# A change to a kernel

A Trainium2 kernel in raw Bass. Each change is traced through the code before it is run; then its result is given, and at the end why.

## The inputs

From the reference program:

~~~python
kernel_name = 'mk_xattn_ffn_d1_seqx_r4_acd5a2'
~~~

The reference program's inputs, by name, type and shape:

~~~text
x: float32 [16, 256, 256]
ctx_1024: float32 [16, 256, 256]
L0_xattn_Wq: float32 [256, 256]
L0_xattn_Wk: float32 [256, 256]
L0_xattn_Wv: float32 [256, 256]
L0_xattn_Wo: float32 [256, 256]
L0_ffn_gate_w: float32 [2, 256]
L0_ffn_w1: float32 [2, 256, 1024]
L0_ffn_b1: float32 [2, 1024]
L0_ffn_w2: float32 [2, 1024, 256]
L0_ffn_b2: float32 [2, 256]
L0_ffn_sw1: float32 [256, 1024]
L0_ffn_sb1: float32 [1024]
L0_ffn_sw2: float32 [1024, 256]
L0_ffn_sb2: float32 [256]
~~~

## The kernel

This version passes the check below. Parts that the changes do not touch are left out, as marked.

~~~python
from contextlib import ExitStack
import concourse.bass as bass
from concourse import mybir
ALU = mybir.AluOpType
ACT = mybir.ActivationFunctionType
AX_X = mybir.AxisListType.X
F32 = mybir.dt.float32
F32R = mybir.dt.float32r
BF16 = mybir.dt.bfloat16
I32 = mybir.dt.int32
P = 128
BATCH, SEQ, D = 16, 256, 256
HEADS, HD = 16, 16
PAIRS = HEADS // 2
BLOCK = 64
NBLK = SEQ // BLOCK
HIDDEN = 1024
EXPERTS = 3
DC = D // P
TT = SEQ // P
HT = HIDDEN // P
UNITS = HT // 2
CHUNK = 2 * P
TILE = TT * P
YCOLS = D + 4
QUEUE = BATCH * SEQ + TILE
QROWS = 2 * QUEUE
SKIPPED = 1 << 20
FIRST_LEFT, SECOND_LEFT = BATCH, BATCH + 1
PLACE_STEPS, CHOOSE_STEPS = 5, 7
EPS = 1e-5
QSCALE = HD ** -0.5
HROW = 64
SLOTS3 = 3 * HD
ROWS = SLOTS3 + 2 * NBLK
DOUBLES = PAIRS * TT // 2
VISITS = DOUBLES // 2
S_JOBS = [("s", j) for j in range(2 * DOUBLES) if j // 2 % 2 == 0]
ST_JOBS = [("st", j) for j in range(HEADS)]
NEXT_JOBS = [("xT", 0), ("k", 0), ("q", 0), ("v", 0)] + S_JOBS[:2]
# ... lines 41 to 53 stand in the diff
    "st": ("exp_done", HEADS), "at": ("at_lo", 1), "wo": ("x1_done", 1),
    "x2T": ("x2_lo", DC), "xr": ("xr_lo", 1), "rk": ("ranked", 1),
}
PROJ_ORDER = (1, 0, 2, 3)
W1_PIECES = EXPERTS * DC * HIDDEN // 512
W2_PIECES = EXPERTS * HT // 2
EARLY_PIECES = 4
STAGES, LATE_STAGES = 7, 3
SLOTS = [n % STAGES for n in range(2 * STAGES)]
SLOTS += [n % LATE_STAGES for n in range(W1_PIECES + W2_PIECES - len(SLOTS))]
SEMS = (
    "ident_loaded indicator_loaded consts_loaded proj_loaded0 proj_loaded1 proj_loaded2 proj_loaded3 "
    "stage_loaded0 stage_loaded1 stage_loaded2 stage_loaded3 stage_loaded4 stage_loaded5 stage_loaded6 "
    "x_loaded res_loaded ctx_loaded first_q_bounced first_k_bounced q_bounced k_bounced "
    "q_spread0 q_spread1 k_spread0 k_spread1 m_bounced shift_spread w1_stored "
    "w1_loaded0 w1_loaded1 w1_loaded2 w1_loaded3 w1_again0 w1_again1 w1_again2 w1_again3 bias_loaded tile_x_loaded tile_y_loaded "
    "x_queued y_queued padded out_done "
    "xT_full q_full k_full v_full s_full mT_full st_full pv_done at_full wo_full x2T_full xr_full rk_full "
    "hid_full w2_done table_full "
    "proj_hi xT_hi q_hi k_hi c_hi v_copied mT_hi exp_done log_done guessed at_hi x2_hi xr_hi relu_done stage_hi table_relu "
    "table_hi level_hi "
    "bias_summed consts_made consts_read proj_lo stage_lo_dve ln1_step ln1_done ln2_step ln2_done xT_lo q_lo k_lo "
    "max_done m_lo inverted checked t_done at_lo x1_done gate_step masked ranked x2_lo xr_lo y_done r_done "
    "level_sum level_made ids_moved last_low "
    "zeroed stage_lo_pool veps1_done veps2_done rstd1_done rstd2_done c_lo hl_done table_lo "
    "place_step placed left_made pad_made"
# ... lines 80 to 82 left out
def flat(ap):
    return ap.rearrange("p a b -> p (a b)")
def xattn_ffn(nc, x, ctxT, wT, w1, w2, b1, b2, gate_w, ident, indicator, blocksum, headsum, places, out):
    with ExitStack() as ctx:
# ... lines 87 to 90 left out
        sem = {name: ctx.enter_context(nc.semaphore(name)) for name in SEMS}
        wp_hi, wp_lo = sb("wp_hi", [P, 4, DC, D]), sb("wp_lo", [P, 4, DC, D])
        W1 = sb("W1", [P, EXPERTS, UNITS, 2, DC, CHUNK])
# ... lines 94 to 108 left out
        T = sb("T", [P, PAIRS, SEQ])
        qn = T[:, 0:4, :].rearrange("p (part c) t -> p part c t", part=2)
        kn = T[:, 4:8, :].rearrange("p (part c) t -> p part c t", part=2)
        QP, KP = sb("QP", [P, PAIRS, SEQ]), sb("KP", [P, PAIRS, SEQ])
        V = sb("V", [P, TT, HEADS, 32])
        PT = sb("PT", [P, 4, TT, SEQ])
        nmax = sb("nmax", [P, TT, HEADS * NBLK])
# ... lines 116 to 130 left out
        work = ps("work", [P, WORK_BANKS, 512])
        nd = ps("nd", [P, 2, 2, SEQ])
        hid, acc = ps("hid", [P, 2, 2, SEQ]), ps("acc", [P, TT, D])
        scratch_q = nc.dram_tensor("scratch_q", [2, D, SEQ], F32, kind="Internal").ap()
        scratch_k = nc.dram_tensor("scratch_k", [2, D, SEQ], F32, kind="Internal").ap()
        scratch_m = nc.dram_tensor("scratch_m", [2, HEADS * NBLK, SEQ], F32, kind="Internal").ap()
# ... lines 137 to 139 left out
        w1q = nc.dram_tensor("w1q", [2, UNITS, P, 2 * DC * CHUNK], F32, kind="Internal").ap()
        out_rows = out.rearrange("n t d -> (n t) d")
        def w1_piece(n):
            e, c, half = n // 4, n // 2 % 2, n % 2
            us = slice(2 * half, 2 * half + 2)
            return (w1[:, e, c, 512 * half:512 * half + 512].rearrange("p (a b) -> p a b", a=2),
                    W1[:, e, us, 0, c, :], W1[:, e, us, 1, c, :])
        def w2_piece(n):
            return tuple(w[:, 2 * n:2 * n + 2, :] for w in (w2, w2_hi, w2_lo))
        pieces = [w1_piece(n) for n in range(4)] + [w2_piece(n) for n in range(4)]
        pieces += [w1_piece(n) for n in range(4, W1_PIECES)] + [w2_piece(n) for n in range(4, W2_PIECES)]
        def stage(n, like):
            s = (h32[:, 0], h32[:, 1], yp[:, :, :], *(PT[:, k] for k in range(4)))[SLOTS[n]]
            return flat(s)[:, 0:512].rearrange("p (a b) -> p a b", a=2)
        def loaded(n):
            return sem[f"stage_loaded{SLOTS[n]}"], 16 * SLOTS[:n + 1].count(SLOTS[n])
        def by_vector(n):
            return n % 2 == 1 and n < 2 * STAGES
        def low_done(n):
            return (sem["stage_lo_dve" if by_vector(n) else "stage_lo_pool"],
                    sum(by_vector(m) == by_vector(n) for m in range(n + 1)))
        def slot_pieces(k):
            return range(EARLY_PIECES + 2 * (k - 1), EARLY_PIECES + 2 * k)
        def low_half(g, a):
            by_dve = tile_unit(BATCH - 2, 2)
# ... lines 165 to 170 stand in the diff
            return GUESSED_EARLY if type(i) is int and i < 3 else GUESSED
        def guess_count(i, p):
            done = guessed(i).index(p) + 1
            if type(i) is int and i < 3:
                return len(GUESSED_EARLY) * i + done
            return len(GUESSED) * i + 3 * (len(GUESSED_EARLY) - len(GUESSED)) + done
        def inverses(i, p):
            done = p + 1 - sum(q <= p for q in guessed(i))
            if type(i) is int and i < 3:
                return (PAIRS - len(GUESSED_EARLY)) * i + done
            return (PAIRS - len(GUESSED)) * i + done - 3 * (len(GUESSED_EARLY) - len(GUESSED))
        def shared_unit(n, u):
            if type(n) is int and n == BATCH - 1:
                return tile_unit(BATCH - 2, u) + UNITS
            return UNITS * n + u if type(n) is int and n < 2 else 2 * UNITS * (n - 1) + u
        def tile_unit(m, u):
            if type(m) is int and m >= BATCH - 1:
                return tile_unit(BATCH - 3, u) + UNITS * (m - BATCH + 4)
            if type(m) is int and m == BATCH - 2:
                return tile_unit(BATCH - 3, u) + UNITS
            return 2 * UNITS * m + UNITS + u
        block = ctx.enter_context(nc.Block())
        def spread_q(engine, half):
            for slot, part in enumerate((0, 1, 0)):
                src = scratch_q[part].rearrange("(p s d) t -> s d p t", s=2, d=HD)
# ... lines 196 to 199 left out
        def _(sp):
# ... lines 201 to 216 left out
            def spread_k(half):
                for slot, part in enumerate((0, 0, 1)):
# ... lines 219 to 228 left out
            def shift(n):
                sp.wait_ge(sem["m_lo"], n + 1)
                rows = HEADS * NBLK
# ... lines 232 to 244 left out
            def load_w1(dst, expert, u, done="w1_loaded"):
                sp.dma_start(dst[:, u].rearrange("p h c k -> p (h c k)"), w1q[bass.ds(expert, 1), u]
# ... lines 247 to 255 left out
            def load_tile(m, at=0):
                first = type(m) is int and m == 1
                if at:
                    sp.wait_ge(sem["xr_full"], m - 1)
                row = sp.value_load(chosen[0:1, at:at + 1], min_val=0, max_val=QROWS - TILE)
                expert = sp.value_load(chosen[0:1, at + 1:at + 2], min_val=0, max_val=1)
                for u in range(UNITS):
                    if first:
                        sp.wait_ge(sem["w1_stored"], 32)
                    else:
                        sp.wait_ge(sem["hid_full"], tile_unit(m - 1, u) + 1)
                    load_w1(W1[:, 1], expert, u)
# ... lines 268 to 270 left out
                if not first:
                    sp.wait_ge(sem["relu_done"], 2 * tile_unit(m - 1, UNITS - 1) + 2)
                sp.dma_start(bsel[:, :], b1[:, bass.ds(HT * expert + HT, HT)]).then_inc(sem["bias_loaded"], 16)
                return row
            def iteration(i, next_tile, tile, more, loads=True):
# ... lines 276 to 284 left out
                if more:
                    assert HEADS == 16
# ... lines 287 to 304 left out
            def load_projection(n):
                w = PROJ_ORDER[n]
                sp.dma_start(PT[:, w], wT[w]).then_inc(sem[f"proj_loaded{n}"], 16)
# ... lines 308 to 315 left out
            for dst, src in ((bias1[:, :], b1), (bsum[:, :], blocksum), (hsum[:, :, :], headsum),
                             (gate[:, :, :], bass.AP(tensor=gate_w.tensor, offset=0, ap=[[0, P], [D, 2], [1, D]])),
                             (x1[:, 1, :], bass.AP(tensor=b2.tensor, offset=0, ap=[[0, P], [1, D]])),
                             (flat(mT), bass.AP(tensor=b2.tensor, offset=D, ap=[[0, P], [1, D]])),
# ... lines 320 to 345 left out
            row = load_tile(last, at=2)
            sp.wait_ge(sem["left_made"], 1)
            sp.wait_ge(sem["pad_made"], 1)
            pad = flat(T)[:, 0:TT * YCOLS].rearrange("p (t d) -> p t d", t=TT)
# ... lines 350 to 356 left out
            for u in range(UNITS):
                sp.wait_ge(sem["hid_full"], shared_unit(last, u) + 1)
# ... lines 359 to 370 left out
        def _(pe):
            def claim(i, job, more=True, tile=True):
                whole = [j for j in CYCLE if BANK[j] == BANK[job] and (tile or j != ("xr", 0))]
                same = [j for j in whole if more or j not in NEXT_JOBS]
                at = same.index(job)
                before, iteration = (same[at - 1], i) if at else (whole[-1], i - 1)
                name, count = EVACUATED[before[0]]
                n = iteration + 1 if before in NEXT_JOBS else iteration
                n = n - {"rk": 1, "xr": 3}.get(before[0], 0)
                value = n * count + before[1] + 1
                if type(value) is not int or value > 0:
                    pe.wait_ge(sem[name], value)
                return work[:, BANK[job], :]
            def split_product(dst, stat, mov, second=None):
                steps = [(s, m) for c in range(len(stat)) for s, m in
                         ((stat[c][0], mov[c][0]), (stat[c][0], mov[c][1]), (stat[c][1], mov[c][0]))]
                for n, (s, m) in enumerate(steps):
# ... lines 388 to 400 left out
            def front_xT(n, bank=None):
                bank = claim(n - 1, ("xT", 0)) if bank is None else bank
                pe.wait_ge(sem["ln1_done"], n + 1)
                transposes(bank, xhat1, "xT_full")
            def front_project(n, name, w, src_hi, src_lo, ready, bank=None, tile=True):
                bank = claim(n - 1, (name, 0), tile=tile) if bank is None else bank
# ... lines 407 to 413 left out
            def front_v(n, bank=None):
                bank = claim(n - 1, ("v", 0)) if bank is None else bank
# ... lines 416 to 421 left out
            def scores(i, d, more=True):
                if d % 2 == 0 and d == 0 and type(i) is int and i == 0:
                    banks = [work[:, s, :] for s in range(2)]
                elif d % 2 == 0:
                    banks = [claim(i - 1 if d == 0 else i, ("s", 2 * d + s), more) for s in range(2)]
                else:
                    banks = [flat(nd[:, s]) for s in range(2)]
                    if d > 1:
                        pe.wait_ge(sem["max_done"], 2 * (DOUBLES * i + d - 1))
                    elif type(i) is not int or i > 0:
                        pe.wait_ge(sem["t_done"], PAIRS * i)
                if d in (0, 2):
                    pe.wait_ge(sem[f"q_spread{d // 2}"], 96 * i + 96)
                    pe.wait_ge(sem[f"k_spread{d // 2}"], 96 * i + 96)
                t, g = d // (PAIRS // 2), d % (PAIRS // 2)
                for n in range(2):
                    for s in range(2):
                        rows = slice(HROW * s, HROW * s + SLOTS3)
                        mm = nc.tensor.matmul(banks[s][:, SEQ * n:SEQ * n + SEQ],
                                              R(QP[rows, 2 * g + n, P * t:P * t + P]), R(KP[rows, 2 * g + n, :]),
                                              start=True, stop=True)
                        if n == 1:
                            mm.then_inc(sem["s_full"], 1)
            def visit(i, v, more=True):
                if type(i) is int and i == 0 and v == 1:
                    pe.wait_ge(sem["max_done"], 2)
                scores(i, 2 * v, more)
                scores(i, 2 * v + 1, more)
            def maxima(i):
                bank = claim(i, ("mT", 0))
                pe.wait_ge(sem["max_done"], 2 * DOUBLES * (i + 1))
# ... lines 453 to 459 stand in the diff
                    for s in range(2):
                        rows = slice(HROW * s, HROW * s + ROWS)
                        mm = nc.tensor.matmul(banks[s][:, SEQ * t:SEQ * t + SEQ], R(KP[rows, p, P * t:P * t + P]),
                                              R(QP[rows, p, :]), start=True, stop=True)
                        if t == TT - 1:
                            mm.then_inc(sem["st_full"], 1)
            def values(i, p):
                if p == 0:
                    pe.wait_ge(sem["v_copied"], i + 1)
                if p >= 2:
                    pe.wait_ge(sem["t_done"], PAIRS * i + p - 1)
                pe.wait_ge(sem["exp_done"], HEADS * i + 2 * p + 2)
                for kind in range(2):
                    for s in range(2):
                        for t in range(TT):
                            r = 32 * (2 * s + t)
                            mm = nc.tensor.matmul(nd[r:r + 32, p % 2, kind, :],
                                                  V[:, t, 2 * p + s, :] if kind == 0 else bsum[:, :],
                                                  PT[:, (2 * p + s) % 4, t, :], start=True, stop=True)
                mm.then_inc(sem["pv_done"], 1)
            def attention_out(i, more):
                bank = claim(i, ("at", 0), more).rearrange("p (c t) -> p c t", c=DC)
                for c in range(DC):
                    pe.wait_ge(sem["t_done"], PAIRS * i + 4 * c + 4)
                    for r in range(NBLK):
# ... lines 485 to 489 left out
            def project_out(i, more):
                bank = claim(i, ("wo", 0), more)
# ... lines 492 to 502 left out
            def prep_tokens(i, more):
                bank = claim(i, ("x2T", 0), more)
                pe.wait_ge(sem["ln2_done"], i + 1)
                if type(i) is not int or i > 0:
                    pe.wait_ge(sem["relu_done"], 2 * last_odd(i) + 2)
                transposes(bank, xhat2, "x2T_full", apart=hid[:, 1, 0, :])
            def last_odd(i):
                if type(i) is int and i == BATCH - 1:
                    return tile_unit(BATCH - 2, 1)
                if type(i) is int and i < 3:
                    return shared_unit(i - 1, UNITS - 1)
                return tile_unit(i - 2, UNITS - 1)
# ... lines 515 to 525 left out
            def up(g, u, weights, tokens, second=None):
                if type(g) is not int or g >= 2:
                    pe.wait_ge(sem["relu_done"], 2 * (g - 1))
                for a in range(2):
                    cols = slice(P * a, P * a + P)
                    mm = split_product(hid[:, u % 2, a, :],
# ... lines 532 to 535 left out
            def down(g, u, first_row, fresh):
                for h, parts in ((hh, (w2_hi, w2_lo)), (hl, (w2_hi,))):
                    for a in range(2):
                        if h is hh:
                            pe.wait_ge(sem["relu_done"], 2 * g + a + 1)
                        else:
                            pe.wait_ge(*low_half(g, a))
                        for w in parts:
                            row = w[:, bass.ds(first_row + 2 * u + a, 1), :]
                            for t in range(TT):
                                first = fresh and h is hh and a == 0 and t == 0 and w is w2_hi
                                mm = nc.tensor.matmul(acc[:, t, :], R(h[:, u % 2, a, P * t:P * t + P]),
                                                      R(row), start=first,
                                                      stop=u == UNITS - 1 and h is hl and a == 1,
                                                      skip_group_check=True)
                mm.then_inc(sem["w2_done"], 1)
            def shared_up(n, u):
                if u == 0:
                    pe.wait_ge(sem["x2_lo"], DC * n + 1)
                up(shared_unit(n, u), u, W1[:, 0], Xs, (sem["x2_lo"], DC * n + DC) if u == 0 else None)
            def shared_down(n, u):
                if u == 0:
                    if type(n) is int and n == BATCH - 1:
                        pe.wait_ge(sem["r_done"], n - 1)
                    elif type(n) is not int or n > 2:
                        pe.wait_ge(sem["r_done"], n - 2)
                    elif n > 0:
                        pe.wait_ge(sem["level_sum"], n)
                down(shared_unit(n, u), u, 0, u == 0)
            def tile_up(m, u, weights=W1[:, 1], tokens=Xr):
# ... lines 566 to 569 left out
                elif m == FIRST_LEFT:
                    pe.wait_ge(sem[f"w1_again{u}"], 16)
                up(tile_unit(m, u), u, weights, tokens)
            def tile_down(m, u, expert):
                if u == 0:
                    if type(m) is int and m >= BATCH - 2 and m != BATCH - 1:
                        pe.wait_ge(sem["r_done"], m - 1)
                    else:
                        pe.wait_ge(sem["y_done"], m + 2 if type(m) is not int or m < BATCH - 1 else BATCH)
                    if type(m) is int and m == 1:
                        pe.wait_ge(sem["level_made"], 2)
                    for t in range(TT):
                        nc.tensor.matmul(acc[:, t, :], R(level_row[:, :]), R(level[:, bass.ds(expert, 1), :]),
                                         start=t == 0, stop=False, skip_group_check=True)
                down(tile_unit(m, u), u, HT * expert + HT, False)
            def table(e):
                pe.wait_ge(sem["y_done"], e + 1)
                for h, parts, ready in ((hh, (w2_hi, w2_lo), "table_relu"), (hl, (w2_hi,), "table_lo")):
                    pe.wait_ge(sem[ready], e + 1)
                    chunks = h[:, :, :, :].rearrange("p u a (k m) -> p (u a k) m", m=P)
                    for k in range(HT):
                        for w in parts:
                            mm = nc.tensor.matmul(acc[:, e, :], R(chunks[:, k, :]), R(w[:, HT * (1 + e) + k, :]),
                                                  start=h is hh and k == 0 and w is w2_hi,
                                                  stop=h is hl and k == HT - 1, skip_group_check=True)
                mm.then_inc(sem["table_full"], 1)
            def fill(n, m, tile, p, expert):
                if tile:
                    way, u = FILLED.get(p, (None, 0))
                    if way == "up":
# ... lines 600 to 607 stand in the diff
                if shared:
                    shared_up(n, 0)
                    shared_up(n, 1)
                    ranks(n, claim(i, ("rk", 0), tile=tile))
                visit(i, 2, more)
                if shared:
                    shared_down(n, 0)
                    shared_up(n, 2)
                visit(i, 3, more)
                if shared:
                    shared_down(n, 1)
                if tile:
                    shared_up(n, 3)
                maxima(i)
                if more:
                    front_xT(i + 1)
                    front_project(i + 1, "k", 1, c_hi, c_lo, "c_lo")
                if tile:
                    tile_tokens(m, claim(i, ("xr", 0), more))
                    expert = pe.value_load(chosen[0:1, 1:2], min_val=0, max_val=1)
                    shared_down(n, 2)
                else:
                    expert = None
# ... lines 631 to 649 stand in the diff
                    table(i - 1)
                attention_out(i, more)
                if tile:
                    tile_up(m, 3)
                if more:
                    visit(i + 1, 0)
                else:
                    tile_tokens(m + 1, work[:, BANK["v", 0], :])
                project_out(i, more)
                if tile:
                    tile_down(m, 2, expert)
                if more:
                    front_v(i + 1)
                if tile:
                    tile_down(m, 3, expert)
                if not more:
                    expert = pe.value_load(chosen[0:1, 1:2], min_val=0, max_val=1)
                    tile_up(m + 1, 0)
                    tile_up(m + 1, 1)
                    tile_down(m + 1, 0, expert)
                prep_tokens(i, more)
                return expert
            pe.wait_ge(sem["ident_loaded"], 16)
            front_xT(0, work[:, 2, :])
            pe.wait_ge(sem["proj_lo"], 1)
            front_project(0, "k", 1, c_hi, c_lo, "c_lo", flat(nd[:, 1]))
            pe.wait_ge(sem["proj_lo"], 2)
            front_project(0, "q", 0, a_hi, a_lo, "xT_lo", flat(nd[:, 0]))
            pe.wait_ge(sem["proj_lo"], 3)
            front_v(0, flat(acc))
# ... lines 680 to 691 left out
            expert = iteration(BATCH - 1, True, True, False)
            last = BATCH - 1
            tile_up(last - 1, 2)
            tile_down(last - 1, 1, expert)
            pe.wait_ge(sem["x2_lo"], DC * BATCH)
            ranks(last, work[:, 2, :])
            tile_up(last - 1, 3)
            tile_down(last - 1, 2, expert)
            shared_up(last, 0)
            tile_down(last - 1, 3, expert)
            shared_up(last, 1)
            shared_down(last, 0)
            shared_up(last, 2)
            shared_down(last, 1)
            shared_up(last, 3)
            shared_down(last, 2)
            tile_tokens(last, work[:, 0, :])
            shared_down(last, 3)
            tile_up(last, 0)
            tile_up(last, 1)
            expert = pe.value_load(chosen[0:1, 3:4], min_val=0, max_val=1)
            tiles = ((last, W1[:, 1], Xr), (FIRST_LEFT, W1[:, 0], Xs), (SECOND_LEFT, W1[:, 2], Xr))
            for (m, weights, tokens), after in zip(tiles, tiles[1:] + (None,)):
                tile_down(m, 0, expert)
                tile_up(m, 2, weights, tokens)
                tile_down(m, 1, expert)
                if after:
                    tile_tokens(after[0], work[:, (after[0] - last) % 2, :])
                tile_up(m, 3, weights, tokens)
                tile_down(m, 2, expert)
                if after:
                    tile_up(after[0], 0, after[1], after[2])
                tile_down(m, 3, expert)
                if after:
                    tile_up(after[0], 1, after[1], after[2])
                    expert = after[0] - FIRST_LEFT
        @block.scalar
        def _(act):
# ... lines 730 to 732 left out
            def work_bank(name, shape="p (c t) -> p c t"):
                return work[:, BANK[(name, 0)], :].rearrange(shape, c=2)
            def front_x(n, src_x=None):
                high(n, "xT_full", work_bank("xT") if src_x is None else src_x, a_hi[:, :, :], "xT_hi")
            def front_k(n, src=None):
                high(n, "k_full", work_bank("k") if src is None else src, kn[:, 0], "k_hi")
            def front_q(n, src=None):
                high(n, "q_full", work_bank("q") if src is None else src, qn[:, 0], "q_hi", QSCALE)
            def front_v(n, src_v=None):
                src_v = work_bank("v") if src_v is None else src_v
                act.wait_ge(sem["v_full"], n + 1)
                for b in range(2):
                    rows = slice(BLOCK * b, BLOCK * b + BLOCK)
                    last = nc.scalar.activation(V[rows, :, :, HD * b:HD * b + HD],
                                                src_v[rows].rearrange("p t (h d) -> p t h d", h=HEADS), ACT.Copy)
                last.then_inc(sem["v_copied"], 1)
            def context_high(n):
                act.wait_ge(sem["ctx_loaded"], 16 * n + 16)
                if type(n) is not int or n > 0:
                    act.wait_ge(sem["v_full"], n)
                nc.scalar.activation(R(c_hi[:, :, :]), ctx_in[:, :, :], ACT.Copy).then_inc(sem["c_hi"], 1)
            def split_high(n):
                act.wait_ge(*loaded(n))
                nc.scalar.activation(R(pieces[n][1]), stage(n, pieces[n][1]), ACT.Copy).then_inc(sem["stage_hi"], 1)
            def exps(i, j):
# ... lines 758 to 765 stand in the diff
                act.wait_ge(sem["log_done"], guess_count(i, p))
                nc.scalar.activation(guess[:, p % 2], guess[:, p % 2], ACT.Exp, scale=-1.0).then_inc(sem["guessed"], 1)
            def relu(g, u, bias):
                act.wait_ge(sem["hid_full"], g + 1)
                if type(g) is not int or g >= 2:
                    act.wait_ge(*low_half(g - 2, 1))
                    act.wait_ge(sem["w2_done"], g - 1)
                for a in range(2):
                    for dst in (h32[:, u % 2, a, :], R(hh[:, u % 2, a, :])):
                        last = nc.scalar.activation(dst, hid[:, u % 2, a, :], ACT.Relu,
                                                    bias=bias[:, 2 * u + a:2 * u + a + 1])
                    last.then_inc(sem["relu_done"], 1)
            def shared_relu(n, u):
                relu(shared_unit(n, u), u, bias1[:, 0:HT])
            def tile_relu(n, u):
                if u == 0:
                    act.wait_ge(sem["bias_loaded"], 16 * n)
                relu(tile_unit(n, u), u, bsel)
            def tile_high(n, src, tokens=Xr):
                high(n - 1, "xr_full", src, tokens[:, 0], "xr_hi")
            def tokens_high(i):
                for c in range(DC):
                    high(DC * i + c, "x2T_full", x2T_chunk(c), Xs[:, 0, c], "x2_hi")
            def table_relu(e):
                act.wait_ge(sem["w2_done"], UNITS * (e + 1))
                act.wait_ge(sem["hl_done"], 2 * UNITS * (e + 1))
# ... lines 792 to 797 left out
                nc.scalar.activation(R(level[:, 1 - e, :]), yt[:, e, 0:D], ACT.Copy).then_inc(sem["level_hi"], 1)
            def splits(i, k):
                if type(i) is int and i == 0:
                    for n in slot_pieces(k):
                        split_high(n)
            def iteration(i, shared, tile, more):
                n, m = i - 1, i - 2
                if more and shared:
                    context_high(i + 1)
                for u in range(UNITS):
                    splits(i, u + 1)
                    if shared and u < UNITS - 1:
                        shared_relu(n, u)
                    if type(i) is int and i in (2, 3) and u == 1:
                        level_high(i - 2)
                if more and not shared:
                    context_high(i + 1)
                high(i, "mT_full", work[:, BANK[("mT", 0)], 0:P], mT[:, 0, :], "mT_hi")
                if tile:
                    shared_relu(n, UNITS - 1)
                splits(i, 5)
                if more:
                    front_x(i + 1)
                    front_k(i + 1)
                if tile:
                    tile_high(m, work_bank("xr"))
# ... lines 824 to 853 stand in the diff
                    tile_relu(m, 2)
                high(i, "at_full", work_bank("at"), a_hi[:, :, :], "at_hi")
                if tile:
                    tile_relu(m, 3)
                splits(i, 10)
                if more:
                    front_v(i + 1)
                else:
                    tile_high(m + 1, work_bank("v"))
                    tile_relu(m + 1, 0)
                    tile_relu(m + 1, 1)
                tokens_high(i)
            def projection_high(n):
                w = PROJ_ORDER[n]
                act.wait_ge(sem[f"proj_loaded{n}"], 16)
                nc.scalar.activation(R(wp_hi[:, w]), PT[:, w], ACT.Copy).then_inc(sem["proj_hi"], 1)
            nc.scalar.preload_act_table_set("natural_log_exp_and_others")
            projection_high(0)
            context_high(0)
            projection_high(1)
            front_x(0, work[:, 2, :].rearrange("p (c t) -> p c t", c=2))
            front_k(0, nd[:, 1])
            front_q(0, nd[:, 0])
            projection_high(2)
            projection_high(3)
# ... lines 879 to 894 left out
            tile_relu(last - 1, 2)
            tile_relu(last - 1, 3)
            for u in range(UNITS):
                shared_relu(last, u)
            tile_high(last, work[:, 0, :].rearrange("p (c t) -> p c t", c=2))
            tile_relu(last, 0)
            tile_relu(last, 1)
            tiles = ((last, bsel, Xr), (FIRST_LEFT, bias1[:, HT:2 * HT], Xs), (SECOND_LEFT, bias1[:, 2 * HT:3 * HT], Xr))
            for (m, bias, tokens), after in zip(tiles, tiles[1:] + (None,)):
                relu(tile_unit(m, 2), 2, bias)
                if after:
                    tile_high(after[0], work[:, (after[0] - last) % 2, :].rearrange("p (c t) -> p c t", c=2), after[2])
                relu(tile_unit(m, 3), 3, bias)
                if after:
                    for u in (0, 1):
                        relu(tile_unit(after[0], u), u, after[1])
        @block.vector
        def _(dve):
# ... lines 913 to 916 left out
            def work_bank(name):
                return work[:, BANK[(name, 0)], :].rearrange("p (c t) -> p c t", c=2)
# ... lines 919 to 947 left out
            def maximum(i, j):
                dve.wait_ge(sem["s_full"], 2 * DOUBLES * i + j + 1)
                d, s = j // 2, j % 2
                t, g = d // (PAIRS // 2), d % (PAIRS // 2)
                bank = work[:, BANK["s", j], :] if d % 2 == 0 else flat(nd[:, s])
# ... lines 953 to 956 left out
            def divide(i, p):
                dve.wait_ge(sem["pv_done"], PAIRS * i + p + 1)
                if p in guessed(i):
                    n = guess_count(i, p)
                    dve.wait_ge(sem["guessed"], n)
# ... lines 962 to 973 left out
            def residual(i):
                dve.wait_ge(sem["wo_full"], i + 1)
                dve.wait_ge(sem["res_loaded"], 16 * i + 16)
                nc.vector.tensor_tensor(x1[:, :, :], work_bank("wo"), x1[:, :, :], ALU.add) \
# ... lines 978 to 986 left out
            def gate_scores(i, e):
                dve.wait_ge(sem["ln2_done"], i + 1)
                for t in range(TT):
                    last = nc.vector.tensor_tensor_reduce(
                        out=PT[:, e, t, :], in0=xhat2[:, t, :], in1=gate[:, e, :], scale=1.0, scalar=0.0,
# ... lines 992 to 1000 left out
            def rank_tokens(n):
# ... lines 1002 to 1004 left out
                bank = work[:, BANK["rk", 0], :]
# ... lines 1006 to 1012 left out
            def finish_shared(n):
                dve.wait_ge(sem["w2_done"], shared_unit(n, UNITS - 1) + 1)
                if type(n) is not int or n > 0:
                    dve.wait_ge(sem["y_queued"], 32 * n)
                nc.vector.tensor_tensor(yp[:, :, 0:D], acc[:, :, :], x1[:, :, :], ALU.add)
                nc.vector.tensor_scalar(yp[:, :, D:D + 1].bitcast(I32), ids[:, :, None], float(-QUEUE), None,
                                        ALU.add).then_inc(sem["y_done"], 1)
# ... lines 1020 to 1023 left out
            def finish_tile(n):
                dve.wait_ge(sem["w2_done"], tile_unit(n, UNITS - 1) + 1)
# ... lines 1026 to 1028 left out
            def last_low(g, u):
                for a in range(2):
                    dve.wait_ge(sem["relu_done"], 2 * g + a + 1)
# ... lines 1032 to 1043 left out
                dve.wait_ge(sem["stage_hi"], n + 1)
                _, hi, lo = pieces[n]
                nc.vector.tensor_tensor(R(lo), stage(n, lo), hi, ALU.subtract).then_inc(sem["stage_lo_dve"], 1)
            def splits(i, k):
                if type(i) is int and i == 0:
                    for n in slot_pieces(k):
                        if by_vector(n):
                            split_low(n)
            def iteration(i, shared, tile, more):
                n, m = i - 1, i - 2
                norm1 = more and (type(i) is not int or i + 2 < BATCH)
                for v in range(1, VISITS):
                    for j in range(4 * v, 4 * v + 4):
                        maximum(i, j)
                    splits(i, v + 1)
                    if shared and v == 1:
                        rank_tokens(n)
                    if type(i) is int and i in (2, 3) and v == 1:
                        level_low(i - 2)
                low(i, "mT_hi", work[:, BANK[("mT", 0)], 0:P], mT[:, 0, :], mT[:, 1, :], "m_lo")
                splits(i, 5)
                if more:
                    front_xT(i + 1)
                    front_k(i + 1)
                if tile:
                    tile_low(m, work_bank("xr"))
# ... lines 1070 to 1077 stand in the diff
                    if p == 5:
                        splits(i, 8)
# ... lines 1080 to 1085 stand in the diff
                splits(i, 9)
                if norm1:
                    norm1_stats(i + 2)
                low(i, "at_hi", work_bank("at"), a_hi[:, :, :], a_lo[:, :, :], "at_lo")
                splits(i, 10)
                if more:
                    maximum(i + 1, 0)
                    maximum(i + 1, 1)
                else:
                    tile_low(m + 1, work_bank("v"))
                residual(i)
                norm2_stats(i)
                if more:
                    maximum(i + 1, 2)
                    maximum(i + 1, 3)
                else:
                    finish_tile(m)
                norm2_apply(i)
                gate_scores(i, 0)
                shared_low(i)
                gate_scores(i, 1)
                if shared:
                    move_ids(n)
                choose(i)
                if tile and more:
                    finish_tile(m)
                if shared and not tile:
# ... lines 1113 to 1115 left out
            def projection_low(n):
                w = PROJ_ORDER[n]
                dve.wait_ge(sem["proj_hi"], n + 1)
                nc.vector.tensor_tensor(R(wp_lo[:, w]), PT[:, w], wp_hi[:, w], ALU.subtract) \
# ... lines 1120 to 1124 left out
            front_xT(0, work[:, 2, :].rearrange("p (c t) -> p c t", c=2))
# ... lines 1126 to 1131 left out
            nc.vector.tensor_copy(R(KP[:, :, :]), x1[:, 0, None, :].to_broadcast([P, PAIRS, SEQ])) \
# ... lines 1133 to 1137 left out
            nc.vector.tensor_tensor(bias2[:, :], bias2[:, :], flat(mT), ALU.add) \
# ... lines 1139 to 1158 left out
            pad = flat(T)[:, 0:TT * YCOLS].rearrange("p (t d) -> p t d", t=TT)
            nc.vector.memset(pad[:, :, 0:D], 0.0)
            nc.vector.memset(pad[:, :, D:YCOLS].bitcast(I32), SKIPPED).then_inc(sem["pad_made"], 1)
            last_low(tile_unit(last - 1, 2), 2)
            last_low(tile_unit(last - 1, 3), 3)
            last_low(shared_unit(last, 0), 0)
            finish_tile(last - 1)
            last_low(shared_unit(last, 1), 1)
            last_low(shared_unit(last, 2), 2)
            last_low(shared_unit(last, 3), 3)
            tile_low(last, work[:, 0, :].rearrange("p (c t) -> p c t", c=2))
            last_low(tile_unit(last, 0), 0)
            finish_shared(last)
            for m, tokens in ((last, Xs), (FIRST_LEFT, Xr), (SECOND_LEFT, None)):
                last_low(tile_unit(m, 1), 1)
                last_low(tile_unit(m, 2), 2)
                if tokens is not None:
                    tile_low(m + 1, work[:, (m + 1 - last) % 2, :].rearrange("p (c t) -> p c t", c=2), tokens)
                last_low(tile_unit(m, 3), 3)
                if tokens is not None:
                    last_low(tile_unit(m + 1, 0), 0)
                finish_tile(m)
        @block.gpsimd
        def _(pool):
# ... lines 1183 to 1195 left out
            def hidden_low(g, u):
                for a in range(2):
                    pool.wait_ge(sem["relu_done"], 2 * g + a + 1)
# ... lines 1199 to 1204 left out
            def place(n, choosing=True, at=0):
# ... lines 1206 to 1236 left out
                nc.gpsimd.tensor_copy(chosen[:, at + 1:at + 2], which[:, :]).then_inc(sem["place_step"], 1)
                nc.gpsimd.tensor_scalar(chosen[:, at:at + 1], ahead[:, :], which[:, 0:1], next0[:, 0:1], ALU.mult,
# ... lines 1239 to 1271 left out
            def load(n):
# ... lines 1273 to 1275 left out
                elif SLOTS[n] >= LATE_STAGES:
# ... lines 1277 to 1287 left out
            def shared_hidden(n, u):
                hidden_low(shared_unit(n, u), u)
            def tile_hidden(n, u):
                hidden_low(tile_unit(n, u), u)
# ... lines 1292 to 1295 left out
            def iteration(i, shared, tile, more):
# ... lines 1297 to 1299 left out
                if shared:
# ... lines 1301 to 1303 left out
                if not shared:
# ... lines 1305 to 1308 left out
                for k in range(3 if shared else 5, 11):
                    splits(i, k)
                if shared:
# ... lines 1312 to 1316 left out
                if shared:
# ... lines 1318 to 1327 left out
                if shared and not tile:
# ... lines 1329 to 1369 left out
            place(last, at=2)
# ... lines 1371 to 1430 left out
~~~

## The check

Each version is built for the chip and then run in the instruction-level simulator with its race detector on. The run must end, and the outputs must be finite and agree with the reference within bounds. A version can fail by a data race, a semaphore race, a deadlock, NaN or inf, wrong values, a read of memory that it has not written, or a refusal by the build. The simulator fills memory that was never written with NaN and refuses most reads of bytes that still belong to an earlier tile.

## Change 1, to the kernel above

~~~diff
--- before.py
+++ after.py
@@ -41,13 +41,16 @@
 OTHERS = ([("mT", 0), ("xT", 0), ("k", 0), ("xr", 0), ("q", 0)] + ST_JOBS
           + [("at", 0)])
 LATE = S_JOBS[:2] + [("wo", 0), ("v", 0), ("x2T", 0)]
-FILLED = {0: ("up", 1), 2: ("down", 0), 4: ("up", 2)}
-CYCLE = [("rk", 0)] + S_JOBS[2:] + OTHERS + LATE
-GUESSED_EARLY, GUESSED = (1, 3, 5, 7), (2, 5, 7)
+FILLED = {1: ("up", 1), 2: ("down", 0), 3: ("up", 2)}
+GROUPS = PAIRS // 2
+SPARE = (1, 0, 0, 1)
+CYCLE = [("rk", 0)] + S_JOBS[2:] + [job for job in OTHERS if job[0] != "st" or job[1] % 4 != 3] + LATE
+GUESSED_EARLY, GUESSED = (1, 3, 5, 7), (1, 3, 5, 7)
 WORK_BANKS = 3
 BANK = {job: job[1] % 2 for job in S_JOBS}
-BANK |= {job: (n + WORK_BANKS - 1) % WORK_BANKS for n, job in enumerate(OTHERS)}
-BANK |= {("rk", 0): 2, ("wo", 0): 2, ("v", 0): 1, ("x2T", 0): 2}
+IN_WORK = [job for job in OTHERS if job[0] != "st" or job[1] % 4 != 3]
+BANK |= {job: (n + WORK_BANKS - 1) % WORK_BANKS for n, job in enumerate(IN_WORK)}
+BANK |= {("at", 0): 2, ("rk", 0): 2, ("wo", 0): 2, ("v", 0): 1, ("x2T", 0): 2}
 EVACUATED = {
     "s": ("max_done", PAIRS * TT), "mT": ("m_lo", 1),
     "xT": ("xT_lo", 1), "k": ("k_lo", 1), "q": ("q_lo", 1), "v": ("v_copied", 1),
@@ -165,6 +168,20 @@
             if type(g) is int and g >= by_dve:
                 return sem["last_low"], 2 * (g - by_dve) + a + 1
             return sem["hl_done"], 2 * g + a + 1
+        def score_bank(j):
+            if j % 4 == 3:
+                return flat(hid[:, SPARE[j // 4]])
+            return work[:, BANK["st", j], :]
+        def relued(i, group):
+            if type(i) is int and i == 0:
+                return None
+            if type(i) is int and i < 3:
+                return shared_unit(i - 1, UNITS - 1)
+            if group == 0 and type(i) is int and i == BATCH - 1:
+                return tile_unit(i - 2, 1)
+            if group == 0:
+                return shared_unit(i - 1, UNITS - 1)
+            return tile_unit(i - 2, SPARE[group])
         def x2T_chunk(c):
             return work[:, BANK["x2T", 0], 0:SEQ] if c == 0 else hid[:, 1, 0, :]
         def guessed(i):
@@ -453,7 +470,13 @@
                 nc.tensor.transpose(bank[:, 0:P], nmax[:, :, :].rearrange("q t r -> q (t r)"), id32[:, :]) \
                     .then_inc(sem["mT_full"], 1)
             def scores_t(i, p, more):
-                banks = [claim(i, ("st", 2 * p + s), more) for s in range(2)]
+                banks = [score_bank(j) if j % 4 == 3 else claim(i, ("st", j), more) for j in (2 * p, 2 * p + 1)]
+                if p % 2:
+                    free = relued(i, p // 2)
+                    if free is not None:
+                        pe.wait_ge(sem["relu_done"], 2 * free + 2)
+                    if p > 1:
+                        pe.wait_ge(sem["exp_done"], HEADS * i + 2 * p - 2)
                 if p == 0:
                     pe.wait_ge(sem["shift_spread"], 32 * i + 32)
                 for t in range(TT):
@@ -600,8 +623,10 @@
                         tile_up(m, u)
                     elif way == "down":
                         tile_down(m, u, expert)
-                elif n >= 0 and p in (1, 3):
-                    shared_down(n, 2 + p // 2)
+                    else:
+                        shared_down(n, 3)
+                elif n >= 0 and p in (1, 2):
+                    shared_down(n, 1 + p)
             def iteration(i, shared, tile, more):
                 n, m = i - 1, i - 2
                 visit(i, 1, more)
@@ -631,19 +656,18 @@
                 if more:
                     front_project(i + 1, "q", 0, a_hi, a_lo, "xT_lo", tile=tile)
                 if tile:
-                    shared_down(n, 3)
                     tile_up(m, 0)
                     if not more:
                         tile_up(m, 1)
                 elif shared:
                     shared_up(n, 3)
-                scores_t(i, 0, more)
-                for p in range(PAIRS):
-                    if more or p != 0:
-                        fill(n, m, tile, p, expert)
-                    if p + 1 < PAIRS:
-                        scores_t(i, p + 1, more)
-                    values(i, p)
+                for group in range(GROUPS):
+                    scores_t(i, 2 * group, more)
+                    scores_t(i, 2 * group + 1, more)
+                    if more or group != 1:
+                        fill(n, m, tile, group, expert)
+                    values(i, 2 * group)
+                    values(i, 2 * group + 1)
                 if tile:
                     tile_down(m, 1, expert)
                 elif shared:
@@ -758,8 +782,7 @@
                 act.wait_ge(sem["st_full"], HEADS * i + j + 1)
                 if j % 2 == 0:
                     act.wait_ge(sem["pv_done"], PAIRS * i + max(j // 2 - 1, 0))
-                nc.scalar.activation(PT[:, j % 4].rearrange("p t q -> p (t q)"), work[:, BANK[("st", j)], :],
-                                     ACT.Exp).then_inc(sem["exp_done"], 1)
+                nc.scalar.activation(PT[:, j % 4].rearrange("p t q -> p (t q)"), score_bank(j), ACT.Exp).then_inc(sem["exp_done"], 1)
             def guess_inverse(i, p):
                 act.wait_ge(sem["pv_done"], PAIRS * i + p + 1)
                 nc.scalar.activation(guess[:, p % 2], nd[:, p % 2, 1, :], ACT.Ln).then_inc(sem["log_done"], 1)
@@ -824,30 +847,25 @@
                 splits(i, 6)
                 if more:
                     front_q(i + 1)
-                if tile:
+                if tile and not more:
                     tile_relu(m, 0)
-                    if not more:
-                        tile_relu(m, 1)
-                elif shared:
+                    tile_relu(m, 1)
+                elif shared and not tile:
                     shared_relu(n, UNITS - 1)
                 if not shared:
                     act.wait_ge(*low_done(2 * STAGES - 1))
                     act.wait_ge(*low_done(2 * STAGES - 2))
-                exps(i, 0)
-                exps(i, 1)
-                for p in range(PAIRS):
-                    if p == 2:
+                for group in range(GROUPS):
+                    for j in range(4):
+                        exps(i, 4 * group + j)
+                    if tile and more and group < 2:
+                        tile_relu(m, group)
+                    if group == 1:
                         splits(i, 7)
-                    if p == 5:
+                    if group == 2:
                         splits(i, 8)
-                    if p + 1 < PAIRS:
-                        exps(i, 2 * p + 2)
-                        exps(i, 2 * p + 3)
-                    if tile and p == 0 and more:
-                        tile_relu(m, 1)
-                    if p in guessed(i):
-                        guess_inverse(i, p)
-                    if shared and not tile and p == 6:
+                    guess_inverse(i, 2 * group + 1)
+                    if shared and not tile and group == 3:
                         table_relu(i - 1)
                 splits(i, 9)
                 if tile:
@@ -1070,8 +1088,6 @@
                 splits(i, 6)
                 if more:
                     front_q(i + 1)
-                if tile:
-                    finish_shared(n)
                 for p in range(PAIRS):
                     if p == 2:
                         splits(i, 7)
@@ -1080,6 +1096,8 @@
                     if p == 0:
                         dve.wait_ge(sem["q_bounced"], 16 * (i + more))
                         dve.wait_ge(sem["k_bounced"], 16 * (i + more))
+                        if tile:
+                            finish_shared(n)
                     divide(i, p)
                     if shared and not tile and p == 4:
                         finish_shared(n)
~~~

### Trace

1. Hunks in order.
 - Constants: `FILLED` becomes {1: up 1, 2: down 0, 3: up 2}; `GROUPS` = 4; `SPARE` = (1,0,0,1). Jobs st 3, 7, 11, 15 leave `CYCLE` and `BANK`; `at` is pinned to work bank 2; `GUESSED` becomes (1,3,5,7).
 - New `score_bank` (st jobs with j%4==3 go to `hid[:, SPARE[j // 4]]`) and `relued`.
 - `scores_t`: uses those banks and adds waits on `relu_done` and `exp_done`.
 - `fill`: slot 0 becomes `shared_down(n, 3)`; the no-tile case runs at p = 1, 2.
 - PE iteration: `shared_down(n, 3)` leaves its place before `tile_up(m, 0)`; the pair loop becomes four groups.
 - ACT: `exps` reads `score_bank(j)`; relus and inverses are placed by group.
 - DVE: `finish_shared(n)` moves into p == 0, ahead of `divide`.

2. Work banks. `IN_WORK` is mT, xT, k, xr, q, st0, 1, 2, 4, 5, 6, 8, 9, 10, 12, 13, 14, at. With (n+2)%3: mT 2, xT 0, k 1, xr 2, q 0, st0 1, st1 2, st2 0, st4 1, and so on to st12 1, st13 2, st14 0. `at` in bank 2 follows st13. `claim` then waits `exp_done` 16i+14, and `value = n * count + before[1] + 1` still uses job number 13. ACT issues exps in j order, so that count means exp 13 is done. `wo` in bank 2 follows `at` through `at_lo`. This closes.

3. Spare banks in a middle trip, such as i = 5, m = 3. `hid` is [P, 2, 2, 256] fp32, so each `hid[:, k]` is 2 KiB, one bank, and `flat` gives 512 columns.
 - st3 goes to hid 1, last used by shared unit 3. `relued(5,0)` = `shared_unit(4,3)`, in hid 1, so its relu read is awaited.
 - st7 goes to hid 0, where `tile_up(m,0)` wrote. `relued(5,1)` = `tile_unit(3,0)`. ACT runs `tile_relu(m,0)` in group 0, before exps 4..7.
 - `tile_up(m,1)` at fill 1 overwrites st3 in hid 1. The wait `HEADS * i + 2 * p - 2` at p = 3 is 16i+4, so exp 3 has read it.
 - st11 goes to hid 0: the wait is 16i+8, exp 7 done. st15 goes to hid 1: 16i+12 and `relued` = tile unit 1, whose relu runs in ACT group 1.
 - `tile_up(m,2)` at fill 3 overwrites st11; exp 11 is covered by 16i+12. `tile_up(m,3)` follows `values(i,7)`, which waits 16i+16, covering st15.
 The orders hold.

4. Do the middle-trip relus receive their downs? `relu` waits `act.wait_ge(sem["w2_done"], g - 1)`, meaning units 0..g-2 are down. `tile_relu(m,0)` needs shared unit 2, and `shared_down(n, 2)` comes before the loop. `tile_relu(m,1)` needs shared unit 3, which is now fill 0 of the same iteration. In the middle trips ACT asks for it in group 1, and PE waits for tile unit 1's relu only at p = 7, in group 3. Fill 0 comes first. No cycle here.

5. First trips. At i = 0 `relued` returns None; only `exp_done` protects hid, and the st jobs are its first score users. At i = 1 `shared_unit(0,3)` = 3 requires `relu_done` 8. ACT issues `shared_relu(n, 3)` before exps; it needs `w2_done` 2, supplied by `shared_down(0,0)` and `(0,1)`. The fills at p = 1, 2 give downs 2 and 3, so `table_relu(0)` gets `w2_done` 4. DVE's `finish_shared(0)` at p == 4 then follows group 2's fill. Trip i = 2 has the same form, with shared unit 7. These close.

6. DVE move. `finish_shared(n)` before `divide(i, 0)` waits for `shared_down(n, 3)`, in fill 0, which precedes `values(i, 0)`. `values` first waits `t_done` at p = 2. `tile_down(m,0)` at fill 2 waits `y_done`, supplied by that `finish_shared`, with no DVE dependency on fill 2. It closes.

7. Last trip: `expert = iteration(BATCH - 1, True, True, False)`, so i = 15, n = 14, m = 13, tile true, more false. PE runs `shared_down(14,2)`, then `tile_up(m, 0)` and, with `if not more`, `tile_up(m, 1)`. Group 0 is next: `scores_t(15,0)`, `scores_t(15,1)`, then `fill(..., 0, ...)`. Unit numbers: `shared_unit(14,3)` = 8 + 96 + 3 = 107 from `2 * UNITS * (n - 1) + u`, that is 8·13 + 3. `tile_unit(13,0)` = 8·13 + 4 = 108 and `tile_unit(13,1)` = 109.

8. Correction to the first sum in step 7: 8·13 + 3 is the formula's value, 107; the "8 + 96 + 3" split is the same number. In `scores_t(15,1)`, p%2 is 1 and `relued(15, 0)` meets `group == 0 and ... i == BATCH - 1`, returning `tile_unit(13, 1)` = 109. PE therefore waits `relu_done` ≥ 220.

9. Who raises `relu_done` to 220? ACT, in `if tile and not more: tile_relu(m, 0); tile_relu(m, 1)`, before any exp of the trip. `tile_relu(13,0)` has g = 108 and waits `w2_done` ≥ 107: units 0..106, where unit 106 is `shared_down(14,2)`, already issued. It can finish, leaving `relu_done` at 218. `tile_relu(13,1)` has g = 109 and waits `w2_done` ≥ 108, which needs unit 107's down, `shared_down(14,3)`.

10. Can unit 107's down be issued elsewhere? The line before `tile_up(m, 0)` was removed. The only one left on the tile path is fill slot 0: `FILLED.get(0)` gives (None, 0), so the new `else` runs `shared_down(n, 3)`, after `scores_t(15,1)` on the same PE stream. The table products increment `table_full`, not `w2_done`, and each `down` increments it once, matching `finish_shared`'s wait of unit + 1. So `w2_done` stands at 107.

11. The cycle: PE waits for `relu_done` 220 in `scores_t(15,1)`; ACT waits for `w2_done` 108 in `tile_relu(13,1)`; the increment to 108 sits behind PE's wait. The Trainium skill's overview gives each engine its own instruction stream, synchronized only through semaphores, so nothing can step over the wait. Pool or DVE progress cannot raise `w2_done`.

12. Remaining places in that trip. Group 1 skips its fill since `tile_up(m,1)` ran early, and `relued(15,1)` = tile unit 0 is consistent. Neither is reached. The omitted ACT call for the last iteration must carry tile and not more to match PE, and `tile_high(m + 1, ...)` in its else branch fits that.

13. Weighing: no unordered access to hid or the work banks appears in earlier trips, and operands and bank sizes are legal. The closed wait loop in the last batch does not depend on timing. The forecast is a hang between PE and ACT at iteration 15.

Verdict before the run: it deadlocks (chance of passing: 3 in 100).

### Result

The version deadlocked.

~~~text
DeadlockException: Deadlock detected!
simulate(): machine quiescent with 43 timeline(s) still parked — deadlock:
  core 0 I-3788: parked on SemWait { wait: SyncWait { sync_type: semaphore, id: 172, ant_name: Some("relu_done"), wait_mode: sem_ge_imm, wait_value: Some(220), wait_reg: None }, receive_overhead_ns: 29 }
  core 0 I-5827: parked on SemW
~~~

## Trying a fix

Step 11 found this fault. The message's parked `relu_done` wait for 220 is its PE wait in the last trip. The second timeline is cut. Only that trip needs `shared_down(n, 3)` before `tile_up(m, 0)`; its fill 0 must then be skipped to keep one down per unit.

~~~diff
--- before.py
+++ after.py
@@ -657,4 +657,6 @@
                     front_project(i + 1, "q", 0, a_hi, a_lo, "xT_lo", tile=tile)
                 if tile:
+                    if not more:
+                        shared_down(n, 3)
                     tile_up(m, 0)
                     if not more:
@@ -665,5 +667,5 @@
                     scores_t(i, 2 * group, more)
                     scores_t(i, 2 * group + 1, more)
-                    if more or group != 1:
+                    if more or group > 1:
                         fill(n, m, tile, group, expert)
                     values(i, 2 * group)
~~~

Unit 107's down now precedes the wait for 220, so `w2_done` reaches 108 and ACT can finish `tile_relu(13, 1)`. Fills 0 and 1 are both skipped in that trip, keeping the counts at one per unit; fills 2 and 3 remain. Middle trips keep the changed order. The remaining risk is a race or wrong value that the early stop hid, or a left-out Pool order, but the recounted bank and semaphore orders hold. Chance of passing: 87 in 100.

The patched version passed the check.

The pass confirms that the restored order lets the last trip end. It does not test either hunk alone, and the patched version was not run on a chip. The patch cures the fault. It gives up the later place of `shared_down(n, 3)` in that one trip and keeps it in the other tile trips. By the printed waits, a place after `tile_up(m, 1)` and before the group loop would also serve. So the last trip needs the down ahead of the wait for 220 in `scores_t(15, 1)`, and not ahead of `tile_up(m, 0)` as the text before the patch says.

## Why change 1 failed

The rule is in the code: a wait is safe only if no increment it needs, directly or through another engine, is queued behind it on the waiting engine. Before the change, `shared_down(n, 3)` stood ahead of the two early tile units and of all transposed scores. The Trainium skill's debugging page lists unsatisfiable semaphore waits as a cause of hangs, so a chip would hang as well (not run).

The trace in hindsight. The forecast of a deadlock was right. Steps 8 to 11 decided it, and they hold. Steps 9 and 12 rest partly on a left-out ACT call for the last trip. The message confirms the value 220, but its printed part shows no `w2_done` wait, so that half of the cycle comes from the code. The patched version keeps the spare `hid` banks and the moved `finish_shared(n)`, and it passed, which supports steps 2 to 6 in the simulator.

To carry over. When an accumulation step is moved later on one engine's queue, check every form of trip, the special first and last ones included: every wait on that queue between its old and its new place, whether new or old, must be able to pass without the increment that step gives, also where that increment would act through another engine.
